# A change to a kernel

A Trainium2 kernel in Tile for eight cores. Each change is traced through the code before it is run; then its result is given, and at the end why.

## The reference

~~~python
import numpy as np
import jax
import jax.numpy as jnp
def _softmax(x, axis=-1):
    return jax.nn.softmax(x, axis=axis)
def _gelu(x):
    return jax.nn.gelu(x, approximate=True)
def _silu(x):
    return jax.nn.silu(x)
def _sigmoid(x):
    return jax.nn.sigmoid(x)
def _layernorm(x, axis=-1, eps=1e-5):
    m = jnp.mean(x, axis=axis, keepdims=True)
    v = jnp.var(x, axis=axis, keepdims=True)
    return (x - m) / jnp.sqrt(v + eps)
def _scatter_add(tgt, idx, src, axis=0):
    return tgt.at[idx].add(src)
def _segment_sum(src, seg, n):
    return jax.ops.segment_sum(src, seg, n)
kernel_name = 'mk_adj_resnorm_d1_adj_512_9267eb'
def setup_float32(seed: int = 0):
    np.random.seed(seed)
    _w = jnp.asarray
    def _rec_inputs():
        import jax
        import jax.numpy as jnp
        _gk = jax.random.key(0)
        x = -0.0002928 + 1 * jax.random.normal(jax.random.fold_in(_gk, 1), (16, 1024, 512), jnp.float32)
        _w = (1.0 + jnp.arange(1024, dtype=jnp.float32)) ** -0.5
        _w = _w / _w.mean()
        _pij = jnp.clip(0.00390625 * _w[:, None] * _w[None, :], 0.0, 1.0)
        _a = jax.random.uniform(jax.random.fold_in(_gk, 2), (1024, 1024)) < _pij
        _af = _a.astype(jnp.float32)
        adj = _af
        return x, adj
    x, adj = _rec_inputs()
    def _L0_gnn_setup():
        import jax, jax.numpy as jnp
        import numpy as np
        B, N, D, H = (4, 2048, 512, 8)
        HD = D // H
        key = jax.random.key(0)
        ks = jax.random.split(key, 10)
        x = jax.random.normal(ks[0], (B, N, D), dtype=jnp.float32)
        adj = (jax.random.uniform(ks[1], (N, N)) < 0.1).astype(jnp.float32)
        s = 1.0 / np.sqrt(D)
        Wq = jax.random.normal(ks[2], (D, D), dtype=jnp.float32) * s
        Wk = jax.random.normal(ks[3], (D, D), dtype=jnp.float32) * s
        Wv = jax.random.normal(ks[4], (D, D), dtype=jnp.float32) * s
        Wo = jax.random.normal(ks[5], (D, D), dtype=jnp.float32) * s
        bq = jnp.zeros((D,), jnp.float32)
        bk = jnp.zeros((D,), jnp.float32)
        bv = jnp.zeros((D,), jnp.float32)
        bo = jnp.zeros((D,), jnp.float32)
        return {'x': x, 'adj': adj, 'Wq': Wq, 'bq': bq, 'Wk': Wk, 'bk': bk, 'Wv': Wv, 'bv': bv, 'Wo': Wo, 'bo': bo}
    _L0_gnn_all = _L0_gnn_setup()
    _L0_gnn_in = {k: v for k, v in _L0_gnn_all.items() if k in ('Wq', 'bq', 'Wk', 'bk', 'Wv', 'bv', 'Wo', 'bo', )}
    del _L0_gnn_all
    return {
        "x": x,
        "adj": adj,
        "L0_gnn_Wq": _L0_gnn_in["Wq"],
        "L0_gnn_bq": _L0_gnn_in["bq"],
        "L0_gnn_Wk": _L0_gnn_in["Wk"],
        "L0_gnn_bk": _L0_gnn_in["bk"],
        "L0_gnn_Wv": _L0_gnn_in["Wv"],
        "L0_gnn_bv": _L0_gnn_in["bv"],
        "L0_gnn_Wo": _L0_gnn_in["Wo"],
        "L0_gnn_bo": _L0_gnn_in["bo"],
    }
def reference_float32(x, adj, L0_gnn_Wq, L0_gnn_bq, L0_gnn_Wk, L0_gnn_bk, L0_gnn_Wv, L0_gnn_bv, L0_gnn_Wo, L0_gnn_bo):
    import jax
    import jax.numpy as jnp
    def _L0_gnn_ref(x, adj, Wq, bq, Wk, bk, Wv, bv, Wo, bo):
        import jax, jax.numpy as jnp
        import numpy as np
        B, N, D, H = (4, 2048, 512, 8)
        HD = D // H
        b, n, d = x.shape
        q = (x @ Wq + bq).reshape(b, n, H, HD)
        k = (x @ Wk + bk).reshape(b, n, H, HD)
        v = (x @ Wv + bv).reshape(b, n, H, HD)
        scores = jnp.einsum('bqhd,bkhd->bhqk', q, k) / jnp.sqrt(jnp.float32(HD))
        scores = scores + (1.0 - adj)[None, None, :, :] * -1000000000.0
        attn = jax.nn.softmax(scores, axis=-1)
        out = jnp.einsum('bhqk,bkhd->bqhd', attn, v).reshape(b, n, d)
        return out @ Wo + bo
    x = _layernorm(x + _L0_gnn_ref(x, adj, L0_gnn_Wq, L0_gnn_bq, L0_gnn_Wk, L0_gnn_bk, L0_gnn_Wv, L0_gnn_bv, L0_gnn_Wo, L0_gnn_bo), axis=-1)
    return x
def setup_inputs():
    return {k: jnp.asarray(v).astype(jnp.bfloat16) for k, v in setup_float32(0).items()}
def reference(**inputs):
    out = reference_float32(**{k: v.astype(jnp.float32) for k, v in inputs.items()})
    return jax.tree.map(lambda v: v.astype(jnp.bfloat16), out)
~~~

## The kernel

This version passes the check below.

~~~python
import concourse.bass as bass
import concourse.tile as tile
from concourse import mybir
from concourse.kernels.custom_comms.operand import get_peer_info
from concourse.libnrt import PhysicalAddress, logical_to_physical_core_id
BF = mybir.dt.bfloat16
F32 = mybir.dt.float32
ALU = mybir.AluOpType
AF = mybir.ActivationFunctionType
ET = mybir.EngineType
N, D, H, HD = 1024, 512, 8, 64
NB = 2
KT = N // 128
BIG = 3.0e38
TINY = 1.0e-30
EPS = 1e-5
def input_shard_spec():
    return {"x": (("core_a", "core_b", "hbm"), None, None)}
def kernel(tc: tile.TileContext, ins: dict, outs: list) -> None:
    nc = tc.nc
    out = outs[0]
    x = ins["x"]
    stage_dram = nc.dram_tensor("stage_dram", [16, 8, 128, D], BF, kind="Internal")
    groups = [list(range(8))]
    pid = nc.sync.partition_id()
    from contextlib import ExitStack
    with ExitStack() as es:
        P = lambda **k: es.enter_context(tc.tile_pool(**k))
        const = P(name="const", bufs=1)
        qk = P(name="qk", bufs=1)
        pp = P(name="pp", bufs=10)
        work = P(name="work", bufs=3)
        sps = P(name="sps", bufs=3, space=bass.MemoryType.PSUM)
        mps = P(name="mps", bufs=2, space=bass.MemoryType.PSUM)
        W = {}
        for n in ("Wk", "Wq", "Wv", "Wo"):
            W[n] = const.tile([128, 4, D], BF, name=n)
        xT = [const.tile([128, 4, N], BF, name=f"xT{b}") for b in range(NB)]
        xb = [const.tile([128, KT, D], BF, name=f"xb{b}") for b in range(NB)]
        mask = const.tile([128, KT, N], BF, name="mask")
        bqk = const.tile([128, 3, 4], BF, name="bqk")
        bo_r = const.tile([1, D], BF, name="bo_r")
        ident = const.tile([128, 128], BF, name="ident")
        ones_r = const.tile([1, 128], BF, name="ones_r")
        def wload(eng, n):
            eng.dma_start(out=W[n][:], in_=ins["L0_gnn_" + n][:, :].rearrange("(c p) n -> p c n", p=128))
        wload(nc.scalar, "Wk")
        wload(nc.scalar, "Wq")
        for hh in range(2):
            nc.sync.dma_start_transpose(out=xT[0][:, :, hh * 512:(hh + 1) * 512], in_=x[0, hh * 512:(hh + 1) * 512, :])
        wload(nc.scalar, "Wv")
        for hh in range(2):
            nc.sync.dma_start_transpose(out=mask[:, :, hh * 512:(hh + 1) * 512], in_=ins["adj"][hh * 512:(hh + 1) * 512, :])
        nc.sync.dma_start_transpose(out=xT[1][:], in_=x[1, :, :])
        with nc.allow_non_contiguous_dma(reason="bias columns"):
            for i, n in enumerate(("bq", "bk", "bv")):
                nc.gpsimd.dma_start(out=bqk[:, i, :], in_=ins["L0_gnn_" + n][:].rearrange("(c p) -> p c", p=128))
        nc.gpsimd.dma_start(out=bo_r[:], in_=ins["L0_gnn_bo"][:].unsqueeze(0))
        wload(nc.gpsimd, "Wo")
        for b in range(NB):
            nc.gpsimd.dma_start(out=xb[b][:], in_=x[b, :, :].rearrange("(t p) d -> p t d", p=128))
        bqk_f = const.tile([128, 3, 4], F32, name="bqk_f")
        nc.vector.tensor_copy(bqk_f[:], bqk[:])
        nc.gpsimd.memset(ones_r[:], 1.0)
        mhalf = const.tile([128, 1], F32, name="mhalf")
        nc.gpsimd.memset(mhalf[:], -0.5)
        nc.gpsimd.memset(ident[:], 0.0)
        nc.gpsimd.affine_select(out=ident[:], in_=ident[:], pattern=[[-1, 128]], compare_op=ALU.not_equal,
                                fill=1.0, base=0, channel_multiplier=1)
        V = [const.tile([128, KT, H, 65], BF, name=f"V{b}") for b in range(NB)]
        for b in range(NB):
            nc.gpsimd.memset(V[b][:, :, :, 64:65], 1.0)
        rz_all = const.tile([128, 16, 2, 4], F32, name="rz_all")
        for hh in range(2):
            nc.vector.tensor_scalar(mask[:, :, hh * 512:(hh + 1) * 512], mask[:, :, hh * 512:(hh + 1) * 512],
                                    BIG, TINY, op0=ALU.mult, op1=ALU.max)
        qT, kT = {}, {}
        def proj_qk(kind, b, p, h):
            store, w, bi = (qT, "Wq", 0) if kind == "q" else (kT, "Wk", 1)
            if (b, p) not in store:
                store[(b, p)] = qk.tile([128, N], BF, name=f"{kind}T{p}", tag=f"{kind}T{p}", bufs=2 if p < 2 else 1)
            t = store[(b, p)]
            ps = mps.tile([128, 512], F32, name="m", tag="m")
            for c in range(4):
                nc.tensor.matmul(ps[:], lhsT=W[w][:, c, p * 128:(p + 1) * 128], rhs=xT[b][:, c, h * 512:(h + 1) * 512],
                                 start=c == 0, stop=c == 3)
            nc.vector.tensor_scalar(t[:, h * 512:(h + 1) * 512], ps[:], bqk_f[:, bi, p:p + 1], None, op0=ALU.add)
        def proj_v(b, kt):
            ps = mps.tile([128, 512], F32, name="m", tag="m")
            for c in range(4):
                nc.tensor.matmul(ps[:], lhsT=xT[b][:, c, kt * 128:(kt + 1) * 128], rhs=W["Wv"][:, c, :],
                                 start=c == 0, stop=c == 3)
            nc.scalar.activation(V[b][:, kt, :, 0:64], ps[:].rearrange("p (h d) -> p h d", h=H), AF.Copy)
        cB = const.tile([128, D], BF, name="cB")
        def bias_row():
            ps = mps.tile([128, 512], F32, name="m", tag="m")
            for c in range(4):
                nc.tensor.matmul(ps[0:1, :], lhsT=bqk[:, 2, c:c + 1], rhs=W["Wo"][:, c, :], start=c == 0, stop=c == 3)
            crow = const.tile([1, D], BF, name="crow")
            nc.vector.tensor_tensor(crow[:], ps[0:1, :], bo_r[:], op=ALU.add)
            ps2 = mps.tile([128, 512], F32, name="m", tag="m")
            nc.tensor.matmul(ps2[:], lhsT=ones_r[:], rhs=crow[:], start=True, stop=True)
            nc.vector.tensor_copy(cB[:], ps2[:])
            for b in range(NB):
                nc.gpsimd.tensor_tensor(xb[b][:], xb[b][:], cB[:].unsqueeze(1).to_broadcast([128, KT, D]), op=ALU.add)
        chunks = [(0, 0), (0, 1), (1, 0), (1, 1)]
        ptiles = {}
        attn = {}
        def scores(s, us):
            b, hh = chunks[s // 4]
            p = s % 4
            q0 = hh * 512
            sp = []
            for u in us:
                ps = sps.tile([128, 2, 512], F32, name="s", tag="s")
                for h in range(2):
                    nc.tensor.matmul(ps[:, h, :], lhsT=kT[(b, p)][h * 64:(h + 1) * 64, u * 128:(u + 1) * 128],
                                     rhs=qT[(b, p)][h * 64:(h + 1) * 64, q0:q0 + 512], start=True, stop=True)
                sp.append(ps)
            for u, ps in zip(us, sp):
                if u % 2 == 0:
                    ptiles[(s, u // 2)] = pp.tile([128, 2, 2, 512], BF, name="pt", tag="pt")
                pt = ptiles[(s, u // 2)]
                nc.scalar.activation(pt[:, u % 2, :, :], ps[:], AF.Exp, scale=0.125)
                if u % 2 == 1:
                    m = mask[:, u - 1:u + 1, q0:q0 + 512].unsqueeze(2).to_broadcast([128, 2, 2, 512])
                    nc.vector.tensor_tensor(pt[:], pt[:], m, op=ALU.min)
        def av(s, half):
            b, hh = chunks[s // 4]
            p = s % 4
            ps = mps.tile([128, 2, 2, 65], F32, name="m", tag="m")
            for j in range(2):
                qt = half * 2 + j
                for h in range(2):
                    for kt in range(KT):
                        nc.tensor.matmul(ps[:, j, h, :], lhsT=ptiles[(s, kt // 2)][:, kt % 2, h, qt * 128:(qt + 1) * 128],
                                         rhs=V[b][:, kt, 2 * p + h, :], start=kt == 0, stop=kt == KT - 1)
            c = s // 4
            for j in range(2):
                qt = half * 2 + j
                if p == 0:
                    attn[(c, qt)] = work.tile([128, D], BF, name=f"at{qt}", tag=f"at{qt}", bufs=2)
            if p == 0 and half == 0:
                pass
            rz = rz_all[:, s, half, :].rearrange("p (j h) -> p j h", j=2)
            nc.vector.reciprocal(rz, ps[:, :, :, 64])
            for j in range(2):
                qt = half * 2 + j
                nc.vector.tensor_tensor(attn[(c, qt)][:, p * 128:(p + 1) * 128].rearrange("p (h d) -> p h d", h=2),
                                        ps[:, j, :, 0:64], rz[:, j, :].unsqueeze(2).to_broadcast([128, 2, 64]), op=ALU.mult)
        def oproj(c, qt, send):
            b, hh = chunks[c]
            at = attn.pop((c, qt))
            tp = mps.tile([128, 4, 128], BF, name="m", tag="m")
            for p in range(4):
                nc.tensor.transpose(tp[:, p, :], at[:, p * 128:(p + 1) * 128], ident[:])
            aT = work.tile([128, 4, 128], BF, name="aT", tag="aT")
            nc.scalar.activation(aT[:], tp[:], AF.Copy)
            ps = mps.tile([128, 512], F32, name="m", tag="m")
            for p in range(4):
                nc.tensor.matmul(ps[:], lhsT=aT[:, p, :], rhs=W["Wo"][:, p, :], start=p == 0, stop=p == 3)
            y = work.tile([128, D], F32, name="y", tag="y")
            nc.vector.tensor_tensor(y[:], ps[:], xb[b][:, hh * 4 + qt, :], op=ALU.add)
            st = work.tile([128, 6], F32, name="st", tag="st")
            nc.vector.bn_stats(st[:], y[:])
            mv = work.tile([128, 2], F32, name="mv", tag="mv")
            nc.vector.bn_aggr(mv[:], st[:])
            rs = work.tile([128, 2], F32, name="rs", tag="rs")
            nc.gpsimd.tensor_scalar_add(mv[:, 1:2], mv[:, 1:2], EPS)
            nc.gpsimd.tensor_tensor(rs[:, 0:1], mv[:, 1:2], mhalf[:], op=ALU.pow)
            nc.vector.scalar_tensor_tensor(rs[:, 1:2], mv[:, 0:1], -1.0, rs[:, 0:1], op0=ALU.mult, op1=ALU.mult)
            o = work.tile([128, D], BF, name="o", tag="o", bufs=4)
            nc.scalar.activation(o[:], y[:], AF.Identity, scale=rs[:, 0:1], bias=rs[:, 1:2])
            send(c * 4 + qt, o)
        with tc.collective(replica_groups=groups, shared_outs=[stage_dram[:, :, :, :]], sems=4) as cc:
            def send(i, o):
                b, t = i // 8, i % 8
                nc.sync.dma_start(out=out[b, t * 128:(t + 1) * 128, :], in_=o[:])
                for arm in tc.SwitchCoreId([ET.Pool], n=256):
                    r = arm.logical % 8
                    phys0 = logical_to_physical_core_id(arm.logical - r, arm.node_id_4)
                    dst = PhysicalAddress.from_phys(phys0, node_id=arm.node_id_4)
                    if r:
                        info = get_peer_info(arm.pa, dst)
                        cc.remote_dma(stage_dram[i, r, :, :], o[:], remote_sem=cc.sems[i // 4], pid=info.peer_pid,
                                      routing_id=info.peer_routing_id, dma_engine_mask=info.peer_dma_mask)
                    else:
                        if i == 0:
                            cc.wait_entry_barrier(synchronizes=[stage_dram[:, :, :, :]])
                        if i % 4 == 3:
                            tot = 0
                            for rr in range(1, 8):
                                src = PhysicalAddress.from_phys(
                                    logical_to_physical_core_id(arm.logical + rr, arm.node_id_4), node_id=arm.node_id_4)
                                tot += bin(get_peer_info(src, arm.pa).peer_dma_mask).count("1")
                            cc.wait_inc(cc.sems[i // 4], 4 * tot, acquire=[stage_dram[i - 3:i + 1, :, :, :]])
                if i % 4 == 3:
                    for ii in range(i - 3, i + 1):
                        t = ii % 8
                        for bb in (b,):
                            dst = out[:, t * 128:(t + 1) * 128, :].rearrange("(r b) p d -> b p r d", b=2)[bb][:, 1:8, :]
                            src = stage_dram[ii, 1:8, :, :].rearrange("r p d -> p r d")
                            nc.sync.dma_start(out=dst, in_=src, cond=pid == 0)
            fill = {s: [] for s in range(17)}
            Q = lambda b, p, h: (lambda: proj_qk("q", b, p, h))
            K = lambda b, p: [lambda: proj_qk("k", b, p, 0), lambda: proj_qk("k", b, p, 1)]
            VV = lambda b, ks: [(lambda kt=kt: proj_v(b, kt)) for kt in ks]
            O = lambda c, qs: [(lambda qt=qt: oproj(c, qt, send)) for qt in qs]
            fill[0] = K(0, 1) + [Q(0, 1, 0)] + VV(0, range(8))
            fill[1] = K(0, 2) + [Q(0, 2, 0)] + K(0, 3)
            fill[2] = [Q(0, 3, 0), bias_row, Q(0, 0, 1), Q(0, 1, 1)] + K(1, 0)
            fill[3] = [Q(0, 2, 1), Q(0, 3, 1)] + K(1, 1)
            fill[4] = O(0, [0, 1]) + [Q(1, 0, 0)]
            fill[5] = O(0, [2, 3]) + VV(1, [0, 1])
            fill[6] = VV(1, [2, 3, 4])
            fill[7] = VV(1, [5, 6, 7]) + [Q(1, 1, 0)]
            fill[8] = K(1, 2) + [Q(1, 2, 0)] + O(1, [0, 1])
            fill[9] = K(1, 3) + [Q(1, 3, 0)] + O(1, [2, 3])
            fill[10] = [Q(1, 0, 1), Q(1, 1, 1)]
            fill[11] = [Q(1, 2, 1), Q(1, 3, 1)]
            fill[12] = O(2, [0, 1])
            fill[13] = O(2, [2, 3])
            for s in range(1, 16):
                fill[s] = [lambda s=s: av(s - 1, 0), lambda s=s: av(s - 1, 1)] + fill[s]
            with tc.manual_schedule(engines={ET.PE}):
                for f in K(0, 0) + [Q(0, 0, 0)]:
                    f()
                for s in range(16):
                    bursts = [[0, 1, 2], [3, 4, 5], [6, 7]]
                    fl = fill[s]
                    for i, us in enumerate(bursts):
                        scores(s, us)
                        lo, hi = len(fl) * i // 3, len(fl) * (i + 1) // 3
                        for f in fl[lo:hi]:
                            f()
                av(15, 0)
                av(15, 1)
                for f in O(3, range(4)):
                    f()
~~~

## The check

Each version is built for the chip and then run in the instruction-level simulator with its race detector on. The run must end, and the outputs must be finite and agree with the reference within bounds. A version can fail by a data race, a semaphore race, a deadlock, NaN or inf, wrong values, a read of memory that it has not written, or a refusal by the build. The simulator fills memory that was never written with NaN and refuses most reads of bytes that still belong to an earlier tile. Tile gives a tile its slot at its first write; tiles of one tag take their slots in the order in which the code first writes them, while other ready work may be reordered; a deadlock over slots is found when the kernel is built.

## Change 1, to the kernel above

~~~diff
--- before.py
+++ after.py
@@ -42,25 +42,29 @@
         bo_r = const.tile([1, D], BF, name="bo_r")
         ident = const.tile([128, 128], BF, name="ident")
         ones_r = const.tile([1, 128], BF, name="ones_r")
-        def wload(eng, n):
-            eng.dma_start(out=W[n][:], in_=ins["L0_gnn_" + n][:, :].rearrange("(c p) n -> p c n", p=128))
+        warm = const.tile([128, 512], BF, name="warm")
+        def wload(eng, n, cols=slice(0, D)):
+            eng.dma_start(out=W[n][:, :, cols], in_=ins["L0_gnn_" + n][:, cols].rearrange("(c p) n -> p c n", p=128))
+        def tload(dst, src, hh):
+            nc.sync.dma_start_transpose(out=dst[:, :, hh * 512:(hh + 1) * 512], in_=src[hh * 512:(hh + 1) * 512, :])
+        nc.gpsimd.memset(warm[:], 0.0)
         wload(nc.scalar, "Wk")
+        tload(xT[0], x[0, :, :], 0)
         wload(nc.scalar, "Wq")
-        for hh in range(2):
-            nc.sync.dma_start_transpose(out=xT[0][:, :, hh * 512:(hh + 1) * 512], in_=x[0, hh * 512:(hh + 1) * 512, :])
-        wload(nc.scalar, "Wv")
-        for hh in range(2):
-            nc.sync.dma_start_transpose(out=mask[:, :, hh * 512:(hh + 1) * 512], in_=ins["adj"][hh * 512:(hh + 1) * 512, :])
-        nc.sync.dma_start_transpose(out=xT[1][:], in_=x[1, :, :])
+        tload(xT[0], x[0, :, :], 1)
         with nc.allow_non_contiguous_dma(reason="bias columns"):
             for i, n in enumerate(("bq", "bk", "bv")):
-                nc.gpsimd.dma_start(out=bqk[:, i, :], in_=ins["L0_gnn_" + n][:].rearrange("(c p) -> p c", p=128))
-        nc.gpsimd.dma_start(out=bo_r[:], in_=ins["L0_gnn_bo"][:].unsqueeze(0))
-        wload(nc.gpsimd, "Wo")
+                nc.scalar.dma_start(out=bqk[:, i, :], in_=ins["L0_gnn_" + n][:].rearrange("(c p) -> p c", p=128))
+        tload(mask, ins["adj"], 0)
+        wload(nc.scalar, "Wv")
+        tload(mask, ins["adj"], 1)
+        tload(xT[1], x[1, :, :], 0)
+        tload(xT[1], x[1, :, :], 1)
+        wload(nc.sync, "Wo")
+        nc.sync.dma_start(out=bo_r[:], in_=ins["L0_gnn_bo"][:].unsqueeze(0))
         for b in range(NB):
-            nc.gpsimd.dma_start(out=xb[b][:], in_=x[b, :, :].rearrange("(t p) d -> p t d", p=128))
+            nc.sync.dma_start(out=xb[b][:], in_=x[b, :, :].rearrange("(t p) d -> p t d", p=128))
         bqk_f = const.tile([128, 3, 4], F32, name="bqk_f")
-        nc.vector.tensor_copy(bqk_f[:], bqk[:])
         nc.gpsimd.memset(ones_r[:], 1.0)
         mhalf = const.tile([128, 1], F32, name="mhalf")
         nc.gpsimd.memset(mhalf[:], -0.5)
@@ -71,7 +75,7 @@
         for b in range(NB):
             nc.gpsimd.memset(V[b][:, :, :, 64:65], 1.0)
         rz_all = const.tile([128, 16, 2, 4], F32, name="rz_all")
-        for hh in range(2):
+        def mask_prep(hh):
             nc.vector.tensor_scalar(mask[:, :, hh * 512:(hh + 1) * 512], mask[:, :, hh * 512:(hh + 1) * 512],
                                     BIG, TINY, op0=ALU.mult, op1=ALU.max)
         qT, kT = {}, {}
@@ -110,24 +114,28 @@
             b, hh = chunks[s // 4]
             p = s % 4
             q0 = hh * 512
-            sp = []
+            res = []
             for u in us:
                 ps = sps.tile([128, 2, 512], F32, name="s", tag="s")
                 for h in range(2):
                     nc.tensor.matmul(ps[:, h, :], lhsT=kT[(b, p)][h * 64:(h + 1) * 64, u * 128:(u + 1) * 128],
                                      rhs=qT[(b, p)][h * 64:(h + 1) * 64, q0:q0 + 512], start=True, stop=True)
-                sp.append(ps)
-            for u, ps in zip(us, sp):
-                if u % 2 == 0:
-                    ptiles[(s, u // 2)] = pp.tile([128, 2, 2, 512], BF, name="pt", tag="pt")
-                pt = ptiles[(s, u // 2)]
-                nc.scalar.activation(pt[:, u % 2, :, :], ps[:], AF.Exp, scale=0.125)
-                if u % 2 == 1:
-                    m = mask[:, u - 1:u + 1, q0:q0 + 512].unsqueeze(2).to_broadcast([128, 2, 2, 512])
-                    nc.vector.tensor_tensor(pt[:], pt[:], m, op=ALU.min)
+                res.append((s, u, ps))
+            return res
+        def expo(item):
+            s, u, ps = item
+            if u % 2 == 0:
+                ptiles[(s, u // 2)] = pp.tile([128, 2, 2, 512], BF, name="pt", tag="pt")
+            nc.scalar.activation(ptiles[(s, u // 2)][:, u % 2, :, :], ps[:], AF.Exp, scale=0.125)
+        def domask(s, up):
+            q0 = chunks[s // 4][1] * 512
+            pt = ptiles[(s, up)]
+            m = mask[:, 2 * up:2 * up + 2, q0:q0 + 512].unsqueeze(2).to_broadcast([128, 2, 2, 512])
+            nc.vector.tensor_tensor(pt[:], pt[:], m, op=ALU.min)
         def av(s, half):
             b, hh = chunks[s // 4]
             p = s % 4
+            c = s // 4
             ps = mps.tile([128, 2, 2, 65], F32, name="m", tag="m")
             for j in range(2):
                 qt = half * 2 + j
@@ -135,27 +143,23 @@
                     for kt in range(KT):
                         nc.tensor.matmul(ps[:, j, h, :], lhsT=ptiles[(s, kt // 2)][:, kt % 2, h, qt * 128:(qt + 1) * 128],
                                          rhs=V[b][:, kt, 2 * p + h, :], start=kt == 0, stop=kt == KT - 1)
-            c = s // 4
-            for j in range(2):
-                qt = half * 2 + j
-                if p == 0:
-                    attn[(c, qt)] = work.tile([128, D], BF, name=f"at{qt}", tag=f"at{qt}", bufs=2)
-            if p == 0 and half == 0:
-                pass
+            if p == 0:
+                attn[(c, half)] = work.tile([128, 2, D], BF, name=f"at{half}", tag=f"at{half}", bufs=2)
             rz = rz_all[:, s, half, :].rearrange("p (j h) -> p j h", j=2)
             nc.vector.reciprocal(rz, ps[:, :, :, 64])
-            for j in range(2):
-                qt = half * 2 + j
-                nc.vector.tensor_tensor(attn[(c, qt)][:, p * 128:(p + 1) * 128].rearrange("p (h d) -> p h d", h=2),
-                                        ps[:, j, :, 0:64], rz[:, j, :].unsqueeze(2).to_broadcast([128, 2, 64]), op=ALU.mult)
-        def oproj(c, qt, send):
-            b, hh = chunks[c]
-            at = attn.pop((c, qt))
+            nc.vector.tensor_tensor(attn[(c, half)][:, :, p * 128:(p + 1) * 128].rearrange("p j (h d) -> p j h d", h=2),
+                                    ps[:, :, :, 0:64], rz.unsqueeze(3).to_broadcast([128, 2, 2, 64]), op=ALU.mult)
+        aTs, ys = {}, {}
+        def trans(c, qt):
+            at = attn[(c, qt // 2)]
             tp = mps.tile([128, 4, 128], BF, name="m", tag="m")
             for p in range(4):
-                nc.tensor.transpose(tp[:, p, :], at[:, p * 128:(p + 1) * 128], ident[:])
-            aT = work.tile([128, 4, 128], BF, name="aT", tag="aT")
+                nc.tensor.transpose(tp[:, p, :], at[:, qt % 2, p * 128:(p + 1) * 128], ident[:])
+            aTs[(c, qt)] = aT = work.tile([128, 4, 128], BF, name="aT", tag="aT", bufs=4)
             nc.scalar.activation(aT[:], tp[:], AF.Copy)
+        def omm(c, qt):
+            b, hh = chunks[c]
+            aT = aTs.pop((c, qt))
             ps = mps.tile([128, 512], F32, name="m", tag="m")
             for p in range(4):
                 nc.tensor.matmul(ps[:], lhsT=aT[:, p, :], rhs=W["Wo"][:, p, :], start=p == 0, stop=p == 3)
@@ -166,11 +170,10 @@
             mv = work.tile([128, 2], F32, name="mv", tag="mv")
             nc.vector.bn_aggr(mv[:], st[:])
             rs = work.tile([128, 2], F32, name="rs", tag="rs")
-            nc.gpsimd.tensor_scalar_add(mv[:, 1:2], mv[:, 1:2], EPS)
-            nc.gpsimd.tensor_tensor(rs[:, 0:1], mv[:, 1:2], mhalf[:], op=ALU.pow)
-            nc.vector.scalar_tensor_tensor(rs[:, 1:2], mv[:, 0:1], -1.0, rs[:, 0:1], op0=ALU.mult, op1=ALU.mult)
+            nc.gpsimd.tensor_scalar_add(rs[:, 1:2], mv[:, 1:2], EPS)
+            nc.gpsimd.tensor_tensor(rs[:, 0:1], rs[:, 1:2], mhalf[:], op=ALU.pow)
             o = work.tile([128, D], BF, name="o", tag="o", bufs=4)
-            nc.scalar.activation(o[:], y[:], AF.Identity, scale=rs[:, 0:1], bias=rs[:, 1:2])
+            nc.gpsimd.tensor_scalar(o[:], y[:], mv[:, 0:1], rs[:, 0:1], op0=ALU.subtract, op1=ALU.mult)
             send(c * 4 + qt, o)
         with tc.collective(replica_groups=groups, shared_outs=[stage_dram[:, :, :, :]], sems=4) as cc:
             def send(i, o):
@@ -197,43 +200,80 @@
                 if i % 4 == 3:
                     for ii in range(i - 3, i + 1):
                         t = ii % 8
-                        for bb in (b,):
-                            dst = out[:, t * 128:(t + 1) * 128, :].rearrange("(r b) p d -> b p r d", b=2)[bb][:, 1:8, :]
-                            src = stage_dram[ii, 1:8, :, :].rearrange("r p d -> p r d")
-                            nc.sync.dma_start(out=dst, in_=src, cond=pid == 0)
-            fill = {s: [] for s in range(17)}
-            Q = lambda b, p, h: (lambda: proj_qk("q", b, p, h))
+                        dst = out[:, t * 128:(t + 1) * 128, :].rearrange("(r b) p d -> b p r d", b=2)[b][:, 1:8, :]
+                        src = stage_dram[ii, 1:8, :, :].rearrange("r p d -> p r d")
+                        nc.sync.dma_start(out=dst, in_=src, cond=pid == 0)
+            Q = lambda b, p, h: [lambda: proj_qk("q", b, p, h)]
             K = lambda b, p: [lambda: proj_qk("k", b, p, 0), lambda: proj_qk("k", b, p, 1)]
             VV = lambda b, ks: [(lambda kt=kt: proj_v(b, kt)) for kt in ks]
-            O = lambda c, qs: [(lambda qt=qt: oproj(c, qt, send)) for qt in qs]
-            fill[0] = K(0, 1) + [Q(0, 1, 0)] + VV(0, range(8))
-            fill[1] = K(0, 2) + [Q(0, 2, 0)] + K(0, 3)
-            fill[2] = [Q(0, 3, 0), bias_row, Q(0, 0, 1), Q(0, 1, 1)] + K(1, 0)
-            fill[3] = [Q(0, 2, 1), Q(0, 3, 1)] + K(1, 1)
-            fill[4] = O(0, [0, 1]) + [Q(1, 0, 0)]
-            fill[5] = O(0, [2, 3]) + VV(1, [0, 1])
-            fill[6] = VV(1, [2, 3, 4])
-            fill[7] = VV(1, [5, 6, 7]) + [Q(1, 1, 0)]
-            fill[8] = K(1, 2) + [Q(1, 2, 0)] + O(1, [0, 1])
-            fill[9] = K(1, 3) + [Q(1, 3, 0)] + O(1, [2, 3])
-            fill[10] = [Q(1, 0, 1), Q(1, 1, 1)]
-            fill[11] = [Q(1, 2, 1), Q(1, 3, 1)]
-            fill[12] = O(2, [0, 1])
-            fill[13] = O(2, [2, 3])
-            for s in range(1, 16):
-                fill[s] = [lambda s=s: av(s - 1, 0), lambda s=s: av(s - 1, 1)] + fill[s]
-            with tc.manual_schedule(engines={ET.PE}):
-                for f in K(0, 0) + [Q(0, 0, 0)]:
+            T = lambda c, qs: [(lambda qt=qt: trans(c, qt)) for qt in qs]
+            O = lambda c, qs: [(lambda qt=qt: omm(c, qt)) for qt in qs]
+            fill = {}
+            fill[0] = K(0, 1) + Q(0, 1, 0) + VV(0, range(8))
+            fill[1] = K(0, 2) + Q(0, 2, 0) + K(0, 3)
+            fill[2] = Q(0, 3, 0) + [bias_row] + Q(0, 0, 1) + Q(0, 1, 1) + K(1, 0)
+            fill[3] = Q(0, 2, 1) + Q(0, 3, 1) + K(1, 1)
+            fill[4] = Q(1, 0, 0) + VV(1, [0]) + T(0, [0, 1]) + O(0, [0])
+            fill[5] = T(0, [2, 3]) + O(0, [1, 2]) + VV(1, [1, 2])
+            fill[6] = O(0, [3]) + VV(1, [3, 4, 5])
+            fill[7] = VV(1, [6, 7]) + Q(1, 1, 0) + K(1, 2)
+            fill[8] = Q(1, 2, 0) + T(1, [0, 1]) + O(1, [0]) + K(1, 3)
+            fill[9] = T(1, [2, 3]) + O(1, [1, 2]) + Q(1, 3, 0)
+            fill[10] = O(1, [3]) + Q(1, 0, 1) + Q(1, 1, 1)
+            fill[11] = Q(1, 2, 1) + Q(1, 3, 1)
+            fill[12] = T(2, [0, 1]) + O(2, [0])
+            fill[13] = T(2, [2, 3]) + O(2, [1])
+            fill[14] = O(2, [2])
+            fill[15] = O(2, [3])
+            bursts = [[0, 1, 2], [3, 4, 5], [6, 7]]
+            masks = {(s, i): m for s in range(16) for i, m in ((0, [0]), (1, [1, 2]), (2, [3]))}
+            with tc.manual_schedule(engines={ET.PE, ET.Activation, ET.DVE}):
+                wps = mps.tile([128, 512], F32, name="m", tag="m")
+                for i in range(8):
+                    nc.tensor.matmul(wps[:], lhsT=warm[:, 0:128], rhs=warm[:], start=True, stop=True)
+                nc.vector.tensor_copy(bqk_f[:], bqk[:])
+                for f in K(0, 0) + Q(0, 0, 0):
                     f()
+                mask_prep(0)
+                prev = None
                 for s in range(16):
-                    bursts = [[0, 1, 2], [3, 4, 5], [6, 7]]
-                    fl = fill[s]
+                    fl = list(fill[s])
+                    avs = [lambda s=s: av(s - 1, 0), lambda s=s: av(s - 1, 1)] if s else []
+                    rest = len(fl) + len(avs)
                     for i, us in enumerate(bursts):
-                        scores(s, us)
-                        lo, hi = len(fl) * i // 3, len(fl) * (i + 1) // 3
-                        for f in fl[lo:hi]:
-                            f()
+                        items = scores(s, us)
+                        n = rest * (i + 1) // 3 - rest * i // 3
+                        if i == 0:
+                            cur = fl[:n]
+                            fl = fl[n:] if n <= len(fl) else []
+                            if s and len(cur) < n:
+                                pass
+                            todo = cur
+                            if i == 0:
+                                fl = avs + fl
+                        else:
+                            todo, fl = fl[:n], fl[n:]
+                            if i == 2:
+                                todo, fl = todo + fl, []
+                        dv = [(lambda m=m: domask(prev[0], m)) for m in masks[prev]] if prev else []
+                        ex = [(lambda it=it: expo(it)) for it in items]
+                        ex.pop(0)()
+                        k = 0
+                        while ex or dv or todo:
+                            if ex:
+                                ex.pop(0)()
+                            if todo:
+                                todo.pop(0)()
+                            if dv:
+                                dv.pop(0)()
+                        prev = (s, i)
+                        if (s, i) == (0, 1):
+                            mask_prep(1)
+                for m in masks[prev]:
+                    domask(15, m)
                 av(15, 0)
+                trans(3, 0)
+                trans(3, 1)
                 av(15, 1)
-                for f in O(3, range(4)):
+                for f in O(3, [0, 1]) + T(3, [2, 3]) + O(3, [2, 3]):
                     f()
~~~

### Trace

1. Hunks in order.
- Loads: new `warm` tile (1 KiB per partition); `wload` gains `cols`; `tload` splits the transposes, all on `nc.sync`; biases move to `nc.scalar`, and `Wo`, `bo_r`, `xb` to `nc.sync`.
- The `bqk_f` copy moves into the scheduled block; the mask loop becomes `mask_prep(hh)`.
- `scores` is split into `scores`, `expo` and `domask`; tags `s` and `pt` are unchanged.
- `av`: `attn` is keyed `(c, half)`, shape `[128, 2, D]`, tags `at0`/`at1`, bufs 2; one 4-D multiply replaces two.
- `oproj` becomes `trans` plus `omm`; `aT` gets bufs 4; the final normalisation moves to GpSimd.
- `send`: the `bb` loop is removed.
- Fill table, burst loop and tail are rewritten; the manual order now covers PE, Activation and DVE.

2. Loads. Could two transposing streams coexist? The Trainium skill's DMA page says two transpose streams from different queues corrupt each other silently. Every `dma_start_transpose` is in `tload` on `nc.sync`, so there is one stream. No default-`cols` call leaves part of W unwritten: `slice(0, D)` covers all 512 columns. Both `hh` halves of `xT[0]`, `mask` and `xT[1]` are loaded. `warm` is memset before the PE reads it.

3. PSUM. `sps` has 3 slots of 2·512·4 = 4 KiB, which is six banks; `mps` has 2 slots of one bank. The total is eight banks, as before. `wps` takes one `m` slot, has no reader, and is released after its eight matmuls. No new bank demand arises.

4. Mask order. Does `domask` run before both exponentials of its pair? Burst 0 covers u = 0, 1, 2 and `masks[(s, 0)]` is [0]; burst 1 covers 3, 4, 5 and gives [1, 2]; burst 2 covers 6, 7 and gives [3]. Each mask runs one burst later through `prev`. The lambda reads `prev[0]` late, but the `while` loop drains `dv` before `prev = (s, i)`. `mask_prep(0)` precedes s = 0, and `mask_prep(1)` is placed after burst (0, 1), while column 512 is first needed at s = 4. This closes.

5. Projections. Are q and k written before their scores? K(0,1) and Q(0,1,0) are in fill[0] for s = 1; K(0,2) and Q(0,2,0) in fill[1] for s = 2; Q(0,3,0) in fill[2] for s = 3; Q(1,0,0) in fill[4] for s = 8; Q(1,1,0) in fill[7] for s = 9; K(1,2) in fill[7] and Q(1,2,0) in fill[8] for s = 10; K(1,3) in fill[8] and Q(1,3,0) in fill[9] for s = 11; second halves in fill[10] and fill[11] for s = 12 to 15. The single-slot tag `kT2` is last read by batch 0 at s = 6, and K(1,2) is emitted in s = 7. `kT3` is last read at s = 7, and K(1,3) comes in s = 8. No slot cycle forms there.

6. pt slots. A step uses four, and s-1 still holds four until `av(s-1, 1)` in step s. Eight is below ten, so no deadlock comes from `pt`.

7. New GpSimd operands. `nc.gpsimd.tensor_scalar(o[:], y[:], mv[:, 0:1], rs[:, 0:1], ...)` has only SBUF operands, which respects the skill's rule that GpSimd cannot touch PSUM. The mean in `mv[:, 0:1]` is no longer disturbed, and `rs[:, 1:2]` is written before the `pow` reads it. (y - mean)·rstd is the required formula.

8. The burst loop at s = 1. fill[1] has 5 items and `avs` has 2, so `rest` = 7. Burst 0: n = 7//3 = 2, `cur = fl[:2]`, then `fl = avs + fl`. Burst 1: n = 14//3 - 2 = 2, both `avs`. Burst 2 takes the rest. So `av(s-1, ·)` never runs in burst 0, whereas the first n fill items do. The last mask of s-1 is emitted in burst 0, so `av` reads masked tiles. Does any burst-0 fill item depend on an `av` of the same step?

9. Transposes need all four column blocks of `attn[(c, half)]`; block p = 3 is written by `av(4c + 3, half)`, which is emitted in step 4c + 4. The cases are s = 4, 8 and 12.
- s = 4: fill is Q, VV, T(0,0), T(0,1), O(0,0), length 5, `rest` = 7, n = 2. Burst 0 gets Q and VV; burst 1 gets `av(3,0)` and `av(3,1)`; burst 2 gets T, T, O. This case is right.
- s = 8: fill is `Q(1, 2, 0) + T(1, [0, 1]) + O(1, [0]) + K(1, 3)`, length 1 + 2 + 1 + 2 = 6, `rest` = 8, n = 8//3 = 2. `cur` is Q(1,2,0) and T(1,0). Then `fl = avs + [T(1,1), O(1,0), K, K]`.

So in burst 0 of s = 8 the loop emits: expo, expo, Q(1,2,0), domask(7,3), expo, `trans(1, 0)`. `av(7, 0)` follows only in burst 1.

10. Following it. `trans(1, 0)` runs `nc.tensor.transpose(tp[:, p, :], at[:, qt % 2, p * 128:(p + 1) * 128], ident[:])` for p = 0..3. `attn[(1, 0)]` was allocated by `av(4, 0)`, with p = 0, and columns 0:384 come from `av(4..6, 0)`. Columns 384:512 are written only by `av(7, 0)`, whose multiply has `p * 128` = 384. Could Tile delay the transpose until that write? Tile tracks dependencies from trace order, so the later write becomes a write-after-read behind the transpose. PE and DVE are held to manual order as well. Nothing supplies those bytes earlier: no memset touches `at0`.

11. What those bytes hold. `at0` has two slots; c = 0 used one. If c = 1 takes the other, columns 384:512 were never written and are NaN. If it takes the slot released after `trans(0, 1)`, the bytes still belong to the c = 0 tile. Both are reads of bytes the current tile never wrote.

12. Remaining places.
- s = 12: fill is T(2,0), T(2,1), O(2,0), length 3, `rest` = 5, n = 1, so T(2,0) again precedes `av(11, 0)`. Same fault, later.
- s = 5, 9 and 13 transpose half 1, written by `av` of the preceding step, so they are sound.
- Tail: `av(15, 0)` precedes `trans(3, 0)` and `trans(3, 1)`, and `av(15, 1)` precedes T(3, [2, 3]). Sound.
- `aT`: at most four are pending against bufs 4. No slot cycle.
- `send`: order of i is 0 to 15, and `bb in (b,)` had only one value, so nothing changes.

13. Weighing. Loads, slots, masks, projections and operands close. The fault of step 9 is fixed by integer arithmetic in the emission loop, so it occurs on every schedule: the transpose of chunk 1, query tile 0 reads columns 384:512 before their only writer. It is met at s = 8, ahead of the repeat at s = 12. A NaN downstream would be a consequence of that read. The forecast is a failure by reading bytes the tile has not written.

Verdict before the run: it reads memory that it has not written, or goes out of bounds (chance of passing: 3 in 100).

### Result

The version produced NaN or inf.

~~~text
concourse.bass_interp.WorkerFailure: Worker process crashed during simulation: 1 (exit code 1), 2 (exit code 1), 3 (exit code 1), 4 (exit code 1), 5 (exit code 1), 6 (exit code 1), 7 (exit code 1), 8 (exit code 1)
Worker 1 raised bass_rust.NonfiniteError: m_2340 has 16384 nan elements, 25%
(The other workers' errors are in this exception's `raised`, and on stderr.)
~~~

## Trying a fix

Step 9 of the trace found this: `trans(1, 0)` precedes `av(7, 0)`. The message's 16384 NaN elements, 25% of `m_2340`, equal one 128 by 128 block of the four in `tp`, as p = 3 gives. `T(2, [0, 1])` at s = 12 slips likewise. Each needs two independent fill items ahead of it.

~~~diff
--- before.py
+++ after.py
@@ -218,9 +218,9 @@
             fill[6] = O(0, [3]) + VV(1, [3, 4, 5])
             fill[7] = VV(1, [6, 7]) + Q(1, 1, 0) + K(1, 2)
-            fill[8] = Q(1, 2, 0) + T(1, [0, 1]) + O(1, [0]) + K(1, 3)
+            fill[8] = Q(1, 2, 0) + K(1, 3) + T(1, [0, 1]) + O(1, [0])
             fill[9] = T(1, [2, 3]) + O(1, [1, 2]) + Q(1, 3, 0)
             fill[10] = O(1, [3]) + Q(1, 0, 1) + Q(1, 1, 1)
-            fill[11] = Q(1, 2, 1) + Q(1, 3, 1)
-            fill[12] = T(2, [0, 1]) + O(2, [0])
+            fill[11] = []
+            fill[12] = Q(1, 2, 1) + Q(1, 3, 1) + T(2, [0, 1]) + O(2, [0])
             fill[13] = T(2, [2, 3]) + O(2, [1])
             fill[14] = O(2, [2])
~~~

At s = 8 burst 0 takes Q and one K item; burst 1 takes both `av` calls and the other K. At s = 12, `rest` = 7, so burst 0 takes the two Q items and burst 1 both `av` calls. Every transpose then follows its writer. The moved queries are needed only at s = 14 and 15, `kT3` is free after s = 7, and an empty fill[11] leaves eight `pt` tiles against ten. A hidden fault in the later sends is the remaining risk. Chance of passing: 85 in 100.

The patched version passed the check.

The pass confirms the cure for both printed orders, on the simulator only, as the patched version was not run on a chip. No run tested the s = 12 hunk alone. The patch keeps the split and merely reorders items, giving up the projections that filled s = 11 between its scores. The burst split itself is the other place to mend: it still ranks items by count, so a changed fill list can bring the slip back.

## Why change 1 failed

The rule comes from the code: `trans(c, qt)` reads all four column blocks of `attn[(c, qt // 2)]`, and block 384:512 is written only by the p = 3 `av`. Before the change both `av` calls stood at the front of `fill[s]`, so each `oproj` followed them.

On a chip this is harm (not run): the PE would transpose whatever bytes lay there, and `omm` would carry them into the output.

The trace in hindsight. Steps 8 to 10 decided it: n = 2 at s = 8, and the recount agrees. Step 11 left open a fresh or a reused slot; the NaN result points to the fresh one. Step 7 is false in "no longer disturbed": the earlier code added `EPS` to `mv[:, 1:2]` only, so the mean column was never disturbed. The repeat that step 12 names, with n = 5//3 = 1, is real in the code, but the failing run did not reach it; the patched version removes it by moving two `Q` items to `fill[12]`.

To carry over. When a kernel deals work items into bursts by integer division, expand the emission order for each step and check that every item follows all the items that write what it reads, as each transpose must follow the `av` calls that write its four column blocks.
